# A change to a kernel

A Trainium2 kernel in Tile for eight cores. Each change is traced through the code before it is run; then its result is given, and at the end why.

## The inputs

From the reference program:

~~~python
kernel_name = 'mk_metaformer_d1_conv_nchw2048_r4_c02cf1'
_drawn_inputs = setup_float32
def setup_float32(seed: int=0):
    np.random.seed(seed)
    _w = jnp.asarray
    def _rec_inputs():
        import jax
        import jax.numpy as jnp
        _gk = jax.random.key(0)
        x = -0.0002221 + 1 * jax.random.normal(jax.random.fold_in(_gk, 1), (16, 512, 24, 8), jnp.float32)
        return x
    x = _rec_inputs()
    def _L0_conv_setup():
        import jax, jax.numpy as jnp
        from jax import lax
        import numpy as np
        B, C, H, W = (16, 512, 24, 8)
        CR = C // 8
        key = jax.random.key(0)
        k1, k2, k3, k4 = jax.random.split(key, 4)
        x = jax.random.normal(k1, (B, C, H, W), dtype=jnp.float32)
        fc1_w = jax.random.normal(k2, (CR, C), dtype=jnp.float32) * (1.0 / np.sqrt(C))
        fc2_w = jax.random.normal(k3, (C, CR), dtype=jnp.float32) * (1.0 / np.sqrt(CR))
        sa_w = jax.random.normal(k4, (1, 2, 7, 7), dtype=jnp.float32) * 0.1
        return {'x': x, 'fc1_w': fc1_w, 'fc2_w': fc2_w, 'sa_w': sa_w}
    _L0_conv_all = _L0_conv_setup()
    _L0_conv_in = {k: v for k, v in _L0_conv_all.items() if k in ('fc1_w', 'fc2_w', 'sa_w')}
    del _L0_conv_all
    def _L0_ffn_setup():
        import jax, jax.numpy as jnp
        import numpy as np
        EPS = 1e-05
        def _bitlinear(x, w):
            rms = jax.lax.rsqrt(jnp.maximum(jnp.mean(w * w), EPS))
            w_quant = jnp.clip(jnp.round(w * rms), -1.0, 1.0) / rms
            w_quant = jax.lax.stop_gradient(w_quant - w) + w
            scale = 127.0 / jnp.maximum(jnp.max(jnp.abs(x), axis=-1, keepdims=True), EPS)
            x_quant = jnp.clip(jnp.round(x * scale), -128.0, 127.0) / scale
            x_quant = jax.lax.stop_gradient(x_quant - x) + x
            return jnp.einsum('bsd,fd->bsf', x_quant, w_quant)
        key = jax.random.key(0)
        k1, k2, k3 = jax.random.split(key, 3)
        n_embd, d_ff = (512, 2048)
        B, S = (4, 512)
        x = jax.random.normal(k1, (B, S, n_embd), dtype=jnp.float32)
        w1 = jax.random.normal(k2, (d_ff, n_embd), dtype=jnp.float32) * 0.02
        w2 = jax.random.normal(k3, (n_embd, d_ff), dtype=jnp.float32) * 0.02
        return {'x': x, 'w1': w1, 'w2': w2}
    _L0_ffn_all = _L0_ffn_setup()
    _L0_ffn_in = {k: v for k, v in _L0_ffn_all.items() if k in ('w1', 'w2')}
    del _L0_ffn_all
    return {'x': x, 'L0_conv_fc1_w': _L0_conv_in['fc1_w'], 'L0_conv_fc2_w': _L0_conv_in['fc2_w'], 'L0_conv_sa_w': _L0_conv_in['sa_w'], 'L0_ffn_w1': _L0_ffn_in['w1'], 'L0_ffn_w2': _L0_ffn_in['w2']}
def setup_float32(seed=0):
    import zlib
    import numpy as np
    out = dict(_drawn_inputs(seed))
    spreads = {}
    factors = {}
    for name, (base, spread) in spreads.items():
        noise = np.random.default_rng([zlib.crc32(name.encode()), seed]).standard_normal(out[name].shape)
        drawn = base * np.exp(spread * noise) if base else spread * noise
        out[name] = jnp.asarray(drawn.astype(out[name].dtype))
    for name, factor in factors.items():
        out[name] = (out[name] * factor).astype(out[name].dtype)
    return out
def setup_inputs():
    return {k: jnp.asarray(v).astype(jnp.bfloat16) for k, v in setup_float32(0).items()}
~~~

## The kernel

This version passes the check below.

~~~python
import concourse.bass as bass
from concourse import mybir
from concourse.libnrt import (
    PhysicalAddress,
    get_dma_mask_from_physical,
    logical_to_physical_core_id,
)
from concourse.masks import make_identity
F32 = mybir.dt.float32
BF = mybir.dt.bfloat16
FP16 = mybir.dt.float16
ALU = mybir.AluOpType
ACT = mybir.ActivationFunctionType
AX = mybir.AxisListType
MAGIC = 1536.0
MESH = ("core_a", "core_b", "hbm")
PIECES = {0: [(0, 0, 128), (1, 0, 64)], 1: [(1, 64, 128), (2, 0, 128)]}
def input_shard_spec():
    return {
        "x": (MESH, None, None, None),
        "L0_ffn_w1": (MESH, None),
        "L0_ffn_w2": (None, MESH),
    }
def kernel(tc, ins, outs):
    nc = tc.nc
    x, fc1, fc2, saw = ins["x"], ins["L0_conv_fc1_w"], ins["L0_conv_fc2_w"], ins["L0_conv_sa_w"]
    w1, w2 = ins["L0_ffn_w1"], ins["L0_ffn_w2"]
    out = outs[0]
    V, S, T, G, SY = nc.vector, nc.scalar, nc.tensor, nc.gpsimd, nc.sync
    ET = mybir.EngineType
    with (
        tc.sbuf_pool(name="const", bufs=1) as cp,
        tc.tile_pool(name="dram", bufs=1, space=bass.MemoryType.DRAM) as dp,
        tc.psum_pool(name="ps", bufs=1) as pp,
    ):
        def psA(shape, dt, name):
            return pp.tile(shape, dt, tag="A", bufs=4, name=name)
        def psT(shape, dt, name):
            return pp.tile(shape, dt, tag="T", bufs=2, name=name)
        def psM(shape, dt, name):
            return pp.tile(shape, dt, tag="M", bufs=2, name=name)
        def sb(shape, dt, name):
            return cp.tile(shape, dt, name=name, tag=name, bufs=1)
        sumall = [sb([1, 8, 2], F32, f"sumall{k}") for k in range(2)]
        w1all = [sb([128, 8, 4, 128], BF, f"w1all{i}") for i in range(2)]
        w2all = sb([128, 8, 2, 512], BF, "w2all")
        gath = [[sb([128, 4, 384], BF, f"gath{k}{d}") for d in range(2)] for k in range(4)]
        xs = sb([128, 2, 4, 192], BF, "xs")
        xv = x.rearrange("b (p j) h w -> p b j (h w)", j=4)
        w1r = sb([128, 2, 512], BF, "w1r")
        w2r = sb([128, 4, 256], BF, "w2r")
        fc1r = sb([64, 512], BF, "fc1r")
        fc2r = sb([128, 4, 64], BF, "fc2r")
        pad = sb([94, 15], BF, "pad")
        V.memset(pad[:], 0.0)
        for ch in range(2):
            (SY if ch else S).dma_start(out=pad[ch * 47 + 20:ch * 47 + 27, 4:11], in_=saw[0, ch])
        SY.dma_start(out=xs[:, 0], in_=xv[:, 0])
        SY.dma_start(out=xs[:, 1], in_=xv[:, 1])
        SY.dma_start(out=w1r[:], in_=w1.rearrange("(i p) c -> p i c", i=2))
        SY.dma_start(out=fc1r[:], in_=fc1[:, :])
        SY.dma_start(out=fc2r[:], in_=fc2.rearrange("(p j) r -> p j r", j=4))
        cc_cm = tc.collective(
            replica_groups=[list(range(8))],
            shared_outs=[*[t[:] for t in sumall], *[t[:] for t in w1all], w2all[:], *[g[:] for p in gath for g in p]], sems=13)
        cc = cc_cm.__enter__()
        ms_cm = tc.manual_schedule(engines={ET.PE, ET.DVE, ET.Activation, ET.Pool})
        ms_cm.__enter__()
        warm = sb([128, 1], F32, "warm")
        V.memset(warm[:], 0.0)
        S.activation(warm[:], warm[:], ACT.Gelu)
        idb = sb([128, 128], BF, "idb")
        make_identity(nc, idb[:])
        ones = sb([128, 128], F32, "ones")
        V.memset(ones[:], 1.0)
        nhalf = sb([128, 1], F32, "nhalf")
        V.memset(nhalf[:], -0.5)
        eps2 = sb([128, 1], F32, "eps2")
        V.memset(eps2[:], 1e-5)
        phalf = sb([128, 1], F32, "phalf")
        V.memset(phalf[:], 0.5)
        idh = sb([128, 128], FP16, "idh")
        make_identity(nc, idh[:])
        rev = sb([96, 96], BF, "rev")
        G.memset(rev[:], 0.0)
        G.affine_select(out=rev[:], in_=rev[:], compare_op=ALU.not_equal, fill=1.0,
                        base=-95, pattern=[[1, 96]], channel_multiplier=1)
        sel = sb([128, 3, 2], BF, "sel")
        V.memset(sel[:], 0.0)
        V.memset(sel[:, 0, 0:1], 1.0)
        V.memset(sel[0:64, 1, 0:1], 1.0)
        V.memset(sel[64:128, 1, 1:2], 1.0)
        V.memset(sel[:, 2, 1:2], 1.0)
        NP = 47 * 15
        pd = dp.tile([94, 15], BF, name="pd")
        S.dma_start(out=pd[:], in_=pad[:])
        S.dma_start(out=w2r[:], in_=w2.rearrange("(p j) f -> p j f", j=4))
        traw = []
        for hf in range(2):
            t = sb([96, 2, 360], BF, f"thalf{hf}")
            for ch in range(2):
                src = pd[0:1, 0:1]
                src = bass.AP(tensor=src.tensor, offset=src.offset + ch * NP + hf * 12 * 15,
                              ap=[[15, 12], [1, 8], [1, 353]])
                SY.dma_start(out=t[:, ch, 0:353], in_=src)
            traw.append(t)
        xt = [sb([128, 512], BF, f"xt{c}") for c in range(3)]
        xn = [sb([128, 512], BF, f"xn{c}") for c in range(3)]
        px, stt, mv, rs1 = {}, {}, {}, {}
        pT = [pp.tile([128, 2, 384], BF, tag="A", bufs=4, name=f"xnT{h}") for h in range(2)]
        def x_transposes(c, psl, v):
            if c not in px:
                px[c] = (psA if c == 2 else psT)([128, 512], BF, "xp")
            for j in range(4):
                T.transpose(px[c][psl, j * 128:(j + 1) * 128], v[:, j, :], idb[:])
        def ln1_bn(c):
            st = stt[c] = sb([128, 6], F32, f"st{c}")
            V.bn_stats(st[:], px[c][:])
            if c < 2:
                S.copy(xt[c][:], px[c][:])
        def ln1_stats(c, mid=None):
            st = stt[c]
            m = mv[c] = sb([128, 2], F32, f"mv{c}")
            V.bn_aggr(m[:], st[:])
            if mid:
                mid()
            V.tensor_scalar(out=m[:, 1:2], in0=m[:, 1:2], scalar1=1e-6, scalar2=None, op0=ALU.add)
            rs1[c] = sb([128, 1], F32, f"rs{c}")
            G.tensor_tensor(out=rs1[c][:], in0=m[:, 1:2], in1=nhalf[:], op=ALU.pow)
        def ln1_apply(c):
            V.tensor_scalar(out=xn[c][:], in0=(px if c == 2 else xt)[c][:], scalar1=mv[c][:, 0:1], scalar2=rs1[c][:],
                            op0=ALU.subtract, op1=ALU.mult)
        def ln1_transposes(c):
            for j in range(4):
                T.transpose(pT[j // 2][:, j % 2, c * 128:(c + 1) * 128], xn[c][:, j * 128:(j + 1) * 128], idb[:])
        ssum = sb([128, 2], F32, "ssum")
        mysum = sb([1, 2, 2], F32, "mysum")
        def sumsq(k, w):
            junk = sb([128, 1024], BF, f"sqw{k}")
            S.activation(junk[:], w, ACT.Square, accum_out=ssum[:, k:k + 1])
        def send_sum(k):
            pm = psM([1, 2], F32, "pm_sum")
            for n in range(2):
                T.matmul(pm[:, n:n + 1], lhsT=ones[:, 0:1], rhs=ssum[:, k:k + 1], start=True, stop=True)
            return pm
        def send_sum2(k, pm):
            (S.copy if k else V.tensor_copy)(mysum[:, k, :], pm[:])
            inc = cc.remote_dma_broadcast_einops(sumall[k][:], mysum[:, k, :], remote_sem=cc.sems[k],
                                                 repeat="R p f -> S p R f")
            cc.wait_inc(cc.sems[k], inc, acquire=[sumall[k][:]])
        th = [sb([128, 1], F32, f"th{k}") for k in range(2)]
        th2 = [sb([128, 1], F32, f"th2{k}") for k in range(2)]
        def threshold(k):
            pm = psM([128, 16], F32, "pm_bc")
            T.matmul(pm[:], lhsT=ones[0:1, :], rhs=sumall[k][:].rearrange("o r k -> o (r k)"), start=True, stop=True)
            return pm
        ggs = [sb([128, 1], F32, f"gg{k}") for k in range(2)]
        def threshold2(k, pm, step):
            gg = ggs[k]
            if step == 0:
                V.tensor_reduce(gg[:], pm[:], axis=AX.X, op=ALU.add)
                return
            V.tensor_scalar(out=gg[:], in0=gg[:], scalar1=0.125 / (2048 * 512), scalar2=0.25e-5, op0=ALU.mult, op1=ALU.max)
            G.tensor_tensor(out=th[k][:], in0=gg[:], in1=phalf[:], op=ALU.pow)
        def rms_scale(k):
            G.tensor_scalar(out=th2[k][:], in0=th[k][:], scalar1=2.0 if k else 2.0 / 512.0, scalar2=0.0, op0=ALU.mult, op1=ALU.add)
        def ternary(k, wt, allt, sem, name, E, mid=None, fill=lambda n: None):
            sh = [128, 4, wt.shape[-1]] if k == 0 else list(wt.shape)
            pos = sb(sh, BF, f"wpos{name}")
            neg = sb(sh, BF, f"wneg{name}")
            q = sb(sh, BF, f"wq{name}")
            fill(0)
            E.tensor_scalar(out=pos[:], in0=wt, scalar1=th[k][:], scalar2=None, op0=ALU.is_gt)
            fill(1)
            E.tensor_scalar(out=neg[:], in0=wt, scalar1=-1.0, scalar2=th[k][:], op0=ALU.mult, op1=ALU.is_gt)
            fill(2)
            if mid:
                mid()
            E.tensor_tensor(out=q[:], in0=pos[:], in1=neg[:], op=ALU.subtract)
            fl = allt[:].rearrange("p r a b -> p r (a b)")
            inc = cc.remote_dma_broadcast_einops(fl, q[:].rearrange("p a b -> p (a b)"),
                                                 remote_sem=sem, repeat="R p f -> S p R f")
            cc.wait_inc(sem, inc, acquire=[allt[:]])
        thalf = []
        def conv_compact():
            for hf in range(2):
                tcmp = sb([96, 2, 24, 8], BF, f"tcmp{hf}")
                G.tensor_copy(tcmp[:], traw[hf][:].rearrange("p c (h w) -> p c h w", w=15)[:, :, :, 0:8])
                thalf.append(tcmp[:].rearrange("p c h w -> p c (h w)"))
        tz = {}
        TZ = {"A": (0, 0, 0, 128, 0), "B": (0, 0, 128, 64, 0), "C": (1, 64, 0, 64, 64), "D": (1, 0, 64, 128, 64)}
        for name in "ABCD":
            tz[name] = sb([128, 2, 256], BF, f"tz{name}")
            V.memset(tz[name][:, :, 192 * (1 - TZ[name][0]):192 * (1 - TZ[name][0]) + 64], 0.0)
        def toeplitz(name):
            b, prow, t0, nt, c0 = TZ[name]
            pt = psT([128, 2, 192], BF, "tzp")
            for ch in range(2):
                for hf in range(2):
                    T.matmul(
                        pt[prow:prow + nt, ch, 96 * (1 - hf):96 * (1 - hf) + 96],
                        lhsT=thalf[hf][:, ch, t0:t0 + nt], rhs=rev[:], is_transpose=True)
            S.copy(tz[name][prow:prow + nt, :, c0:c0 + 192], pt[prow:prow + nt, :, :])
        x1 = [sb([128, 512], BF, f"x1_{c}") for c in range(3)]
        xsum = [sb([128, 1], F32, f"xsum{c}") for c in range(3)]
        yy = [sb([128, 512], BF, f"yy_{c}") for c in range(3)]
        xnT = sb([128, 4, 384], BF, "xnT")
        pool = [sb([128, 4, 2], BF, f"pool{b}") for b in range(2)]
        hs = [sb([64, 1], BF, f"hs{b}") for b in range(2)]
        tca = [sb([128, 512], BF, f"tca{b}") for b in range(2)]
        cak2 = [sb([128, 4], BF, f"cak2{b}") for b in range(2)]
        ssb = [sb([128, 2, 2], BF, f"ssb{b}") for b in range(2)]
        tg = [sb([128, 2], F32, f"tg{b}") for b in range(2)]
        pca = {}
        def at_avg(b):
            pv = psM([128, 4], F32, "pm_avg")
            cs = [c for c, _, _ in PIECES[b]]
            for j in range(4):
                for n, c in enumerate(cs):
                    T.matmul(pv[:, j:j + 1], lhsT=xn[c][:, j * 128:(j + 1) * 128], rhs=sel[:, c, b:b + 1],
                             start=(n == 0), stop=(n == len(cs) - 1))
            S.mul(pool[b][:, :, 0], pv[:], 1.0 / 192.0)
        def at_xnT(b):
            bs = slice(b * 192, (b + 1) * 192)
            for h in range(2):
                S.copy(xnT[:, 2 * h:2 * h + 2, bs], pT[h][:, :, bs])
        fold = sb([128, 4, 168], BF, "fold")
        def at_max_fold(b, step):
            o = b * 192
            if step == 0:
                V.tensor_tensor(out=fold[:, :, 0:96], in0=xnT[:, :, o:o + 96], in1=xnT[:, :, o + 96:o + 192], op=ALU.max)
            elif step == 1:
                V.tensor_tensor(out=fold[:, :, 96:144], in0=fold[:, :, 0:48], in1=fold[:, :, 48:96], op=ALU.max)
            elif step == 2:
                V.tensor_tensor(out=fold[:, :, 144:168], in0=fold[:, :, 96:120], in1=fold[:, :, 120:144], op=ALU.max)
            else:
                V.tensor_reduce(pool[b][:, :, 1], fold[:, :, 144:168], axis=AX.X, op=ALU.max)
        def at_max(b, h):
            bs = slice(b * 192, (b + 1) * 192)
            V.tensor_reduce(pool[b][:, 2 * h:2 * h + 2, 1], pT[h][:, :, bs], axis=AX.X, op=ALU.max)
        def at_fc1(b):
            ph = psM([64, 2], F32, "pm_h")
            for j in range(4):
                T.matmul(ph[:], lhsT=fc1T[:, j, :], rhs=pool[b][:, j, :], start=(j == 0), stop=(j == 3))
            return ph
        def at_relu(b, ph):
            hr = sb([64, 2], F32, f"hr{b}")
            V.tensor_scalar(out=hr[:], in0=ph[:], scalar1=0.0, scalar2=0.0, op0=ALU.max, op1=ALU.add, accum_out=hs[b][:])
        def at_fc2(b):
            pc = pca[b] = psA([128, 512], F32, "pca")
            T.matmul(pc[:], lhsT=hs[b][:].to_broadcast([64, 128]), rhs=fc2T[:], start=True, stop=True)
            pk = psM([128, 4], F32, "pm_col")
            for j in range(4):
                T.matmul(pk[:, j:j + 1], lhsT=fc2T[:, j * 128:(j + 1) * 128], rhs=hs[b][:], start=True, stop=True)
            S.activation(tca[b][:], pc[:], ACT.Tanh, scale=0.5)
            cak = sb([128, 4], F32, f"cak{b}")
            S.activation(cak[:], pk[:], ACT.Tanh, scale=0.5)
            return cak
        def at_gain(b, cak):
            V.tensor_scalar(out=tca[b][:], in0=tca[b][:], scalar1=1.0, scalar2=None, op0=ALU.add)
            V.tensor_scalar(out=cak2[b][:], in0=cak[:], scalar1=0.5 / 512, scalar2=0.5 / 512, op0=ALU.mult, op1=ALU.add)
        def at_mean(b):
            psv = psM([128, 2], F32, "pm_sv")
            if b == 0:
                cols = [(0, 0, 128), (1, 128, 192)]
            else:
                cols = [(0, 128, 256), (1, 256, 384)]
            for n, k0, k1_ in cols:
                for j in range(4):
                    T.matmul(psv[0:k1_ - k0, n:n + 1], lhsT=xnT[:, j, k0:k1_], rhs=cak2[b][:, j:j + 1], start=(j == 0), stop=(j == 3))
            for n, k0, k1_ in cols:
                S.copy(ssb[b][0:k1_ - k0, 0, n:n + 1], psv[0:k1_ - k0, n:n + 1])
        def at_y(b):
            for n, (c, p0, p1) in enumerate(PIECES[b]):
                V.tensor_tensor_reduce(out=yy[c][p0:p1, :], in0=tca[b][p0:p1, :], in1=xn[c][p0:p1, :], scale=0.5,
                                       scalar=-3.0e38, op0=ALU.mult, op1=ALU.max,
                                       accum_out=ssb[b][p0:p1, 1, n:n + 1])
        def at_conv(b, n):
            pg = psM([128, 1], F32, "pm_g")
            k = 0
            for ch in range(2):
                for pn, (tn, (c, p0, p1)) in enumerate(zip("AB" if b == 0 else "CD", PIECES[b])):
                    T.matmul(pg[:], lhsT=tz[tn][p0:p1, ch, n * 128:(n + 1) * 128],
                             rhs=ssb[b][p0:p1, ch, pn:pn + 1], start=(k == 0), stop=(k == 3))
                    k += 1
            S.activation(tg[b][:, n:n + 1], pg[:], ACT.Tanh, scale=0.5)
        def at_gate(b, n):
            V.tensor_scalar(out=tg[b][:, n:n + 1], in0=tg[b][:, n:n + 1], scalar1=0.5, scalar2=0.5, op0=ALU.mult, op1=ALU.add)
        def at_out(b, n):
            c, p0, p1 = PIECES[b][n]
            V.scalar_tensor_tensor(out=x1[c][p0:p1, :], in0=yy[c][p0:p1, :], scalar=tg[b][p0:p1, n:n + 1],
                                   in1=xt[c][p0:p1, :], op0=ALU.mult, op1=ALU.add, accum_out=xsum[c][p0:p1, :])
        w1v = [w[:].rearrange("p r j f -> p j r f") for w in w1all]
        q1T = [sb([128, 4, 128], BF, f"q1T{c}") for c in range(3)]
        q2T = [sb([128, 16, 128], BF, f"q2T{c}") for c in range(3)]
        k1 = [sb([128, 1], F32, f"k1{c}") for c in range(3)]
        hm = [sb([128, 8], F32, f"hm{c}") for c in range(3)]
        hmj = [sb([128, 4], F32, f"hmj{c}") for c in range(3)]
        k1a = [sb([128, 1], F32, f"k1a{c}") for c in range(3)]
        hh = [sb([128, 2048], BF, f"h{c}") for c in range(3)]
        def norm2(c, fill=lambda n: None):
            xc = sb([128, 512], BF, f"xc{c}")
            fill(0)
            V.tensor_scalar(out=xc[:], in0=x1[c][:], scalar1=512.0, scalar2=xsum[c][:], op0=ALU.mult, op1=ALU.subtract)
            fill(1)
            am = sb([128, 4], F32, f"am{c}")
            V.tensor_reduce(am[:, 0:1], xc[:], axis=AX.X, op=ALU.max, apply_absolute_value=True)
            fill(2)
            V.tensor_scalar(out=am[:, 1:2], in0=am[:, 0:1], scalar1=512.0 * 1e-5 * (1e-5 ** 0.5), scalar2=1.0 / 127.0,
                            op0=ALU.max, op1=ALU.mult)
            fill(3)
            V.reciprocal(am[:, 2:3], am[:, 1:2])
            q1 = sb([128, 512], FP16, f"q1{c}")
            V.tensor_scalar(out=q1[:], in0=xc[:], scalar1=am[:, 2:3], scalar2=MAGIC, op0=ALU.mult, op1=ALU.add)
            return q1, am, xc
        vsum = [sb([128, 2], F32, f"vs{c}") for c in range(3)]
        def norm2_sq(c, xc):
            sqc = sb([128, 512], BF, f"sqc{c}")
            S.activation(sqc[:], xc[:], ACT.Square, scale=1.0 / 512.0, accum_out=vsum[c][:, 0:1])
            S.activation(vsum[c][:, 1:2], vsum[c][:, 0:1], ACT.Identity, scale=1.0 / 512.0, bias=eps2[:])
        def norm2_rs(c, am):
            vs = vsum[c]
            G.tensor_tensor(out=k1a[c][:], in0=am[:, 1:2], in1=th2[0][:], op=ALU.mult)
            rs = sb([128, 1], F32, f"rs2{c}")
            G.tensor_tensor(out=rs[:], in0=vs[:, 1:2], in1=nhalf[:], op=ALU.pow)
            return rs
        def fc1_transposes():
            pt = psT([128, 4, 64], BF, "fc1p")
            for j in range(4):
                T.transpose(pt[:, j, :], fc1r[:, j:512:4], idb[0:64, 0:64])
            S.copy(fc1T[:], pt[:])
        def fc2_transposes():
            pt = psT([64, 512], BF, "fc2p")
            for j in range(4):
                T.transpose(pt[:, j * 128:(j + 1) * 128], fc2r[:, j, :], idb[:])
            S.copy(fc2T[:], pt[:])
        fc1T = sb([128, 4, 64], BF, "fc1T")
        fc2T = sb([64, 512], BF, "fc2T")
        w1t = sb([128, 4, 256], BF, "w1t")
        w2t = sb([128, 2, 512], BF, "w2t")
        def w1_transposes():
            pt = psT([128, 4, 256], BF, "w1p")
            for j in range(4):
                for i in range(2):
                    T.transpose(pt[:, j, i * 128:(i + 1) * 128], w1r[:, i, j:512:4], idb[:])
            S.copy(w1t[:], pt[:])
        def w2_transposes():
            pt = psA([128, 2, 512], BF, "w2p")
            for j in range(4):
                for i in range(2):
                    T.transpose(pt[:, i, j * 128:(j + 1) * 128], w2r[:, j, i * 128:(i + 1) * 128], idb[:])
            return pt
        def q1_transposes(c, q1):
            for h in range(2):
                pq = psT([128, 2, 128], FP16, "q1p")
                for j in range(2):
                    jj = 2 * h + j
                    T.transpose(pq[:, j, :], q1[:, jj * 128:(jj + 1) * 128], idh[:])
                S.activation(q1T[c][:, 2 * h:2 * h + 2, :], pq[:], ACT.Copy, bias=-MAGIC)
        def k1_scale(c, am, rs):
            G.tensor_tensor(out=k1[c][:], in0=k1a[c][:], in1=rs[:], op=ALU.mult)
        def mm1_group(c, n, mid=None):
            pa = psA([128, 512], F32, "pa")
            for j in range(4):
                T.matmul(pa[:], lhsT=q1T[c][:, j, :], rhs=w1v[n // 2][:, j, 4 * (n % 2):4 * (n % 2) + 4, :], start=(j == 0), stop=(j == 3))
                if mid and j in mid:
                    mid[j]()
            S.activation(hh[c][:, n * 512:(n + 1) * 512], pa[:], ACT.Gelu, scale=k1[c][:])
        def hmax(c, n):
            V.tensor_reduce(hm[c][:, n:n + 1], hh[c][:, n * 512:(n + 1) * 512], axis=AX.X, op=ALU.max, apply_absolute_value=True)
        q2 = [sb([128, 2048], FP16, f"q2{c}") for c in range(3)]
        def quant2(c):
            m = hm[c]
            V.tensor_scalar(out=hmj[c][:], in0=m[:, 0:4], scalar1=1.0 / 127.0, scalar2=1e-5 / 127.0,
                            op0=ALU.mult, op1=ALU.max, accum_out=m[:, 5:6])
            V.reciprocal(m[:, 6:7], m[:, 5:6])
            for hf in range(2):
                hs_ = slice(hf * 1024, (hf + 1) * 1024)
                V.tensor_scalar(out=q2[c][:, hs_], in0=hh[c][:, hs_], scalar1=m[:, 6:7], scalar2=MAGIC, op0=ALU.mult, op1=ALU.add)
            G.tensor_tensor(out=m[:, 7:8], in0=m[:, 5:6], in1=th2[1][:], op=ALU.mult)
        def q2_transposes(c, hf, eng):
            pq = psT([128, 8, 128], FP16, "q2p")
            for k in range(8):
                T.transpose(pq[:, k, :], q2[c][:, (hf * 8 + k) * 128:(hf * 8 + k + 1) * 128], idh[:])
            dst = q2T[c][:, hf * 8:hf * 8 + 8, :]
            if eng is S:
                S.activation(dst, pq[:], ACT.Copy, bias=-MAGIC)
            else:
                V.tensor_scalar(out=dst, in0=pq[:], scalar1=-MAGIC, scalar2=None, op0=ALU.add)
        oT = {(b, hf): sb([128, 2, 192], BF, f"oT{b}{hf}") for b in range(2) for hf in range(2)}
        oo = [sb([128, 512], BF, f"o{c}") for c in range(3)]
        ov = out.rearrange("(r b) (p j) h w -> b p r (j h w)", b=2, j=4)
        def send(b, hf):
            k = 2 * b + hf
            sems = cc.sems[5 + 2 * k:7 + 2 * k]
            src = oT[b, hf][:].rearrange("p j t -> p (j t)")
            dst = ov[b][:, :, hf * 384:(hf + 1) * 384]
            for arm in tc.SwitchCoreId([ET.Pool, ET.SP], n=256):
                node = arm.node_id_4
                rank = arm.logical % 8
                home = arm.logical - rank
                phys = [logical_to_physical_core_id(home + r, node, trn_type="TRN2") for r in range(8)]
                masks = [get_dma_mask_from_physical(p, phys[0]) for p in phys]
                if rank == 0:
                    cc.wait_entry_barrier(synchronizes=[g[:] for g in gath[k]])
                    SY.dma_start(out=dst[:, 0, :], in_=src)
                    for d, first in ((0, 1), (1, 0)):
                        total = sum(bin(m).count("1") for m in masks[4 * d + first:4 * d + 4])
                        cc.wait_inc(sems[d], total, acquire=[gath[k][d][:]])
                        SY.dma_start(out=dst[:, 4 * d + first:4 * d + 4, :], in_=gath[k][d][:, first:4, :])
                else:
                    pa = PhysicalAddress.from_phys(phys[0], node_id=node)
                    cc.remote_dma(gath[k][rank // 4][:, rank % 4, :], src, remote_sem=sems[rank // 4], pid=pa.pnc,
                                  routing_id=pa.rid, dma_engine_mask=masks[rank])
        def mm2(c, cs_, mid=None):
            po = psA([128, cs_.stop - cs_.start], F32, "po")
            for k in range(16):
                n, rr = k // 4, k % 4
                T.matmul(po[:], lhsT=q2T[c][:, k, :], rhs=w2all[:, 4 * (n % 2) + rr, n // 2, cs_], start=(k == 0), stop=(k == 15))
                if mid and k in mid:
                    mid[k]()
            V.scalar_tensor_tensor(out=oo[c][:, cs_], in0=po[:], scalar=hm[c][:, 7:8], in1=x1[c][:, cs_], op0=ALU.mult, op1=ALU.add)
        def out_half(c, hf):
            pq = psT([128, 2, 128], BF, "op")
            for j in range(2):
                jj = 2 * hf + j
                T.transpose(pq[:, j, :], oo[c][:, jj * 128:(jj + 1) * 128], idb[:])
            if c == 0:
                S.copy(oT[0, hf][:, :, 0:128], pq[:])
            elif c == 1:
                S.copy(oT[0, hf][:, :, 128:192], pq[:, :, 0:64])
                S.copy(oT[1, hf][:, :, 0:64], pq[:, :, 64:128])
            else:
                S.copy(oT[1, hf][:, :, 64:192], pq[:])
        H0, H1, FULL = slice(0, 256), slice(256, 512), slice(0, 512)
        x_transposes(0, slice(0, 128), xs[:, 0, :, 0:128])
        x_transposes(1, slice(0, 64), xs[:, 0, :, 128:192])
        ln1_bn(0)
        ln1_stats(0)
        x_transposes(1, slice(64, 128), xs[:, 1, :, 0:64])
        x_transposes(2, slice(0, 128), xs[:, 1, :, 64:192])
        sumsq(0, w1r[:].rearrange("p i c -> p (i c)"))
        ln1_bn(1)
        ln1_stats(1)
        ln1_apply(0)
        w1_transposes()
        pm = send_sum(0)
        send_sum2(0, pm)
        ln1_apply(1)
        ln1_transposes(0)
        fc1_transposes()
        sumsq(1, w2r[:].rearrange("p i c -> p (i c)"))
        ln1_transposes(1)
        ln1_bn(2)
        at_max(0, 0)
        ln1_stats(2, lambda: at_max(0, 1))
        at_avg(0)
        fc2_transposes()
        pm = threshold(0)
        ph = at_fc1(0)
        threshold2(0, pm, 0)
        threshold2(0, pm, 1)
        at_relu(0, ph)
        pm1 = send_sum(1)
        at_xnT(0)
        conv_compact()
        send_sum2(1, pm1)
        cak = at_fc2(0)
        ln1_apply(2)
        ln1_transposes(2)
        at_xnT(1)
        toeplitz("A")
        toeplitz("B")
        at_avg(1)
        ternary(0, w1t[:, :, 0:128], w1all[0], cc.sems[2], "1a", V)
        at_gain(0, cak)
        at_mean(0)
        at_y(0)
        rms_scale(0)
        at_conv(0, 0)
        at_conv(0, 1)
        pend = {}
        toeplitz("C")
        toeplitz("D")
        def gate0():
            at_max_fold(1, 3)
            at_gate(0, 0)
            at_out(0, 0)
            pend["ph"] = at_fc1(1)
            pend["t"] = threshold(1)
            at_relu(1, pend["ph"])
        ternary(0, w1t[:, :, 128:256], w1all[1], cc.sems[3], "1b", V, gate0, lambda n: at_max_fold(1, n))
        cak = at_fc2(1)
        pt = w2_transposes()
        def fill0(n):
            if n == 1:
                threshold2(1, pend["t"], 0)
            elif n == 2:
                threshold2(1, pend["t"], 1)
                rms_scale(1)
        n2 = norm2(0, fill0)
        norm2_sq(0, n2[2])
        rs = norm2_rs(0, n2[1])
        k1_scale(0, n2[1], rs)
        at_gate(0, 1)
        at_gain(1, cak)
        busy = psM([128, 512], F32, "busy")
        T.matmul(busy[:], lhsT=idb[:], rhs=xn[0][:], start=True, stop=True)
        q1_transposes(0, n2[0])
        at_mean(1)
        S.copy(w2t[:, 0], pt[:, 0])
        at_y(1)
        T.matmul(busy[:], lhsT=idb[:], rhs=xn[0][:], start=True, stop=True)
        at_out(0, 1)
        mm1_group(0, 0, {1: lambda: at_conv(1, 0), 3: lambda: at_conv(1, 1)})
        S.copy(xt[2][:], px[2][:])
        S.copy(w2t[:, 1], pt[:, 1])
        def fill1(n):
            if n == 3:
                at_gate(1, 1)
        at_gate(1, 0)
        at_out(1, 0)
        n2 = norm2(1, fill1)
        ternary(1, w2t[:], w2all, cc.sems[4], "2", V)
        mm1_group(0, 1)
        norm2_sq(1, n2[2])
        rs = norm2_rs(1, n2[1])
        k1_scale(1, n2[1], rs)
        mm1_group(0, 2)
        at_out(1, 1)
        q1_transposes(1, n2[0])
        mm1_group(0, 3)
        n2 = norm2(2)
        mm1_group(1, 0)
        norm2_sq(2, n2[2])
        rs = norm2_rs(2, n2[1])
        k1_scale(2, n2[1], rs)
        q1_transposes(2, n2[0])
        mm1_group(1, 1)
        hmax(0, 0)
        hmax(0, 1)
        hmax(0, 2)
        hmax(0, 3)
        quant2(0)
        mm1_group(1, 2)
        mm1_group(1, 3)
        hmax(1, 0)
        hmax(1, 1)
        mm1_group(2, 0)
        hmax(1, 2)
        mm1_group(2, 1)
        hmax(1, 3)
        quant2(1)
        mm1_group(2, 2)
        q2_transposes(0, 0, S)
        hmax(2, 0)
        mm1_group(2, 3)
        q2_transposes(0, 1, S)
        hmax(2, 1)
        hmax(2, 2)
        hmax(2, 3)
        quant2(2)
        mm2(0, FULL, {3: lambda: q2_transposes(1, 0, S), 8: lambda: q2_transposes(1, 1, S)})
        mm2(1, H0, {1: lambda: q2_transposes(2, 0, S), 5: lambda: out_half(0, 0), 12: lambda: q2_transposes(2, 1, S)})
        mm2(1, H1, {4: lambda: out_half(0, 1), 9: lambda: (out_half(1, 0), send(0, 0))})
        mm2(2, H0, {6: lambda: (out_half(1, 1), send(0, 1))})
        mm2(2, H1, {6: lambda: (out_half(2, 0), send(1, 0))})
        out_half(2, 1)
        send(1, 1)
        ms_cm.__exit__(None, None, None)
        cc_cm.__exit__(None, None, None)
~~~

## The check

Each version is built for the chip and then run in the instruction-level simulator with its race detector on. The run must end, and the outputs must be finite and agree with the reference within bounds. A version can fail by a data race, a semaphore race, a deadlock, NaN or inf, wrong values, a read of memory that it has not written, or a refusal by the build. The simulator fills memory that was never written with NaN and refuses most reads of bytes that still belong to an earlier tile. Tile gives a tile its slot at its first write; tiles of one tag take their slots in the order in which the code first writes them, while other ready work may be reordered; a deadlock over slots is found when the kernel is built.

## Change 1, to the kernel above

~~~diff
--- before.py
+++ after.py
@@ -506,37 +506,37 @@
         at_gain(1, cak)
         busy = psM([128, 512], F32, "busy")
         T.matmul(busy[:], lhsT=idb[:], rhs=xn[0][:], start=True, stop=True)
+        T.matmul(busy[:, 0:64], lhsT=idb[:], rhs=xn[0][:, 0:64], start=True, stop=True)
         q1_transposes(0, n2[0])
         at_mean(1)
         S.copy(w2t[:, 0], pt[:, 0])
         at_y(1)
-        T.matmul(busy[:], lhsT=idb[:], rhs=xn[0][:], start=True, stop=True)
+        T.matmul(busy[:, 0:320], lhsT=idb[:], rhs=xn[0][:, 0:320], start=True, stop=True)
         at_out(0, 1)
-        mm1_group(0, 0, {1: lambda: at_conv(1, 0), 3: lambda: at_conv(1, 1)})
+        S.copy(w2t[:, 1], pt[:, 1])
         S.copy(xt[2][:], px[2][:])
-        S.copy(w2t[:, 1], pt[:, 1])
+        mm1_group(0, 0, {0: lambda: at_conv(1, 0), 3: lambda: at_conv(1, 1)})
         def fill1(n):
             if n == 3:
                 at_gate(1, 1)
         at_gate(1, 0)
         at_out(1, 0)
         n2 = norm2(1, fill1)
-        ternary(1, w2t[:], w2all, cc.sems[4], "2", V)
-        mm1_group(0, 1)
         norm2_sq(1, n2[2])
         rs = norm2_rs(1, n2[1])
         k1_scale(1, n2[1], rs)
-        mm1_group(0, 2)
+        mm1_group(0, 1)
+        ternary(1, w2t[:], w2all, cc.sems[4], "2", V)
         at_out(1, 1)
-        q1_transposes(1, n2[0])
+        mm1_group(0, 2, {3: lambda: q1_transposes(1, n2[0])})
         mm1_group(0, 3)
         n2 = norm2(2)
         mm1_group(1, 0)
+        mm1_group(1, 1)
+        q1_transposes(2, n2[0])
         norm2_sq(2, n2[2])
         rs = norm2_rs(2, n2[1])
         k1_scale(2, n2[1], rs)
-        q1_transposes(2, n2[0])
-        mm1_group(1, 1)
         hmax(0, 0)
         hmax(0, 1)
         hmax(0, 2)
~~~

### Trace

1. The hunk, line by line.
 - New `T.matmul(busy[:, 0:64], ...)`: tag M, PE only.
 - Second busy matmul narrowed to columns 0:320.
 - `S.copy(w2t[:, 1], pt[:, 1])` and `S.copy(xt[2][:], px[2][:])` move ahead of `mm1_group(0, 0)`: ACT, two tag A tiles.
 - `at_conv(1, 0)` moves from j=1 to j=0: tag M.
 - `norm2_sq/norm2_rs/k1_scale(1)` go before `mm1_group(0, 1)`; `ternary(1, ...)` on sems[4] goes after it.
 - `q1_transposes(1)` becomes a callback at j=3 of `mm1_group(0, 2)`: tag T.
 - `mm1_group(1, 1)` goes ahead of `q1_transposes(2)`, which now precedes `norm2_sq(2)`.

2. Are the busy operands legal? `busy` is [128,512] F32, exactly one 2 KiB bank. Columns 0:64 and 0:320 stay inside it, and `xn[0][:, 0:320]` is BF of matching width, written by `ln1_apply(0)`. Nothing reads `busy`, so narrowing leaves no unread gap. All three writes are PE with `start=True`; the Trainium skill's PSUM page states that matmuls complete in program order.

3. Do the two M slots still turn over? First writes run: pm_h(1) in slot a, pm_bc in b, pm_col in a after `at_relu`, busy in b after `threshold2(1, pend["t"], 0)`, which is DVE inside `norm2(0, fill0)`. Then pm_sv takes a after the `cak` tanh. The last busy matmul precedes `mm1_group(0, 0)` on PE, so b frees before the first pm_g. The second pm_g needs a, freed by the ACT copies in `at_mean(1)`. None of these readers waits for a later PE instruction, so no cycle forms.

4. Can the moved ACT copies block? Under `manual_schedule` the ACT order becomes q1T[0] copies, `at_mean` copies, w2t[:,0], w2t[:,1], xt[2], tanh, tanh, Gelu. `pt` is fully written by `w2_transposes`, earlier on PE; `px[2]` was written by the opening transposes. Both sources are therefore ready without `mm1_group(0, 0)`. Releasing px2 and w2p sooner only adds free A slots for `pa`. The other px2 reader, `ln1_apply(2)`, is DVE and far earlier. `at_out(1, 1)` reads xt[2] later.

5. Does `at_conv(1, 0)` at j=0 have its inputs? `if mid and j in mid` accepts key 0. It reads tzC and tzD, written by `toeplitz`, and ssb[1], written by `at_mean(1)` and `at_y(1)`, both issued above it. `at_y(1)` needs `at_gain(1, cak)`, also above. So PE pauses after the first matmul for DVE work that needs nothing from `pa`. The open `pa` group and pm_g have different tags and hence different banks, so pm_g's start flag cannot clear `pa`'s bits.

6. DVE next: `at_gate(1, 0)`, `at_out(1, 0)`, `norm2(1)`, with `at_gate(1, 1)` at fill 3. Both tg[1] columns come from tanh issued in `mm1_group(0, 0)`. x1[1] rows 0:64 come from `at_out(0, 1)`, rows 64:128 from `at_out(1, 0)`, before norm2 reads them.

7. Could ACT and PE lock around `mm1_group(0, 1)`? ACT now runs Square of xc1 first; xc1 depends on DVE and the earlier tanh. The Gelu follows and frees its `pa`. The Pool ops wait on am1, th2[0] and vsum, all produced upstream. No loop.

8. Is the later `ternary(1)` safe across cores? It reads th[1] from `threshold2(1)` and w2t, whose halves are now both copied earlier. Its send on sems[4] depends on local work and on earlier weight broadcasts; every core sends in the same order, and sems[4] has one wait. w2all is first read by `mm2`, much later. The engine carrying the broadcast is not shown, yet nothing needed for that send comes after it.

9. Which `n2` does the callback see? The lambda runs inside `mm1_group(0, 2)`, before `n2 = norm2(2)`, so it gets chunk 1's q1. At j=3 the accumulation has already stopped. The two q1p tiles use both T slots; their earlier tenants, chunk 0's q1p, were drained by ACT. The q1T[1] copies precede the Gelu on ACT and need only the transposes. `mm1_group(1, 0)` reads q1T[1] and k1[1] afterwards: both written.

10. Last block: `norm2(2)` has x1[2] from `at_out(1, 1)`. `mm1_group(1, 1)` needs only chunk 1 data and w1all[0]. `q1_transposes(2, n2[0])` still sees chunk 2; q1T[2] and k1[2] are both written before `mm1_group(2, 0)`. hm and hh inputs are complete before each `hmax`.

11. Forecast: a pure reordering that respects its producers. The riskiest new access is the callback's use of `n2`, closed by `n2 = norm2(2)` standing after `mm1_group(0, 3)`. A pass is expected.

Verdict before the run: it passes the check (chance of passing: 93 in 100).

### Result

The version passed the check.

## Why change 1 passed

A near version read memory that it had not written, or went out of bounds:

~~~text
concourse.bass_interp.WorkerFailure: Worker process crashed during simulation: 2 (exit code 1), 4 (exit code 1), 5 (exit code 1), 6 (exit code 1), 7 (exit code 1)
Worker 2 raised RuntimeError: Attempt to read data for sbuf tensor tg1_220 (id: 75) accessed memory that's uninitialized
(The other workers' errors are in this exception's `raised`, and on stderr.)
~~~

From that version to this one:

~~~diff
--- before.py
+++ after.py
@@ -516,5 +516,5 @@
         S.copy(w2t[:, 1], pt[:, 1])
         S.copy(xt[2][:], px[2][:])
-        mm1_group(0, 0, {0: lambda: at_conv(1, 0)})
+        mm1_group(0, 0, {0: lambda: at_conv(1, 0), 3: lambda: at_conv(1, 1)})
         def fill1(n):
             if n == 3:
@@ -526,5 +526,5 @@
         rs = norm2_rs(1, n2[1])
         k1_scale(1, n2[1], rs)
-        mm1_group(0, 1, {0: lambda: at_conv(1, 1)})
+        mm1_group(0, 1)
         ternary(1, w2t[:], w2all, cc.sems[4], "2", V)
         at_out(1, 1)
~~~

The easiest place to break is column 1 of `tg[1]`. Its first writer is the Tanh at the end of `at_conv(1, 1)`. Its first reader is `at_gate(1, 1)`, which `fill1` issues on DVE at `fill(3)` inside `norm2(1, fill1)`. A read issued before the first write has no producer to wait for; Tile can then only make the later write wait for that read.

The entry `3: lambda: at_conv(1, 1)` in `mm1_group(0, 0, ...)` keeps this right. The Tanh is issued before `norm2(1, fill1)`, so the gate depends on it across engines.

In the near version `mm1_group(0, 0)` held only `at_conv(1, 0)`, and `at_conv(1, 1)` sat in `mm1_group(0, 1)`, issued after `norm2(1, fill1)`. Only column 0 had been written. The message names `tg1_220` as uninitialized. It gives no instruction or column, but column 0 is written before each of its readers, so the read is of column 1, and `at_gate(1, 1)` is the first reader of that column in DVE order.

The deciding rule, that a read must follow the write of its bytes in issue order, comes from the code together with the message. The callback at j=0 is harmless: `at_conv(1, 0)` needs nothing from `pa`, and its PSUM tile has another tag.

On a chip. No chip run of this version is shown, and a pass in the simulator leaves that open.

The trace in hindsight. Step 6 decided it: "Both tg[1] columns come from tanh issued in `mm1_group(0, 0)`", ahead of `at_gate(1, 1)`.

Step 4 is false at "The other px2 reader, `ln1_apply(2)`": `px[2]` has two other readers, since `ln1_bn(2)` also reads it with `bn_stats`. Both are earlier DVE work, so the slot conclusion stands.

Step 11 is false at "a pure reordering": one `busy` matmul is added and another is narrowed to 320 columns. It also ranked the callback's `n2` as riskiest, while the near run broke at `tg[1]`.

Step 8 left the broadcast's engine open as not shown; the pass shows no hang in the simulator.

To carry over. When a callback that produces a value is moved between matmul groups, check that each column it writes is still issued before the fill that reads that column; under Tile a read issued first gets no wait on a later write.
